# A change to a kernel

A Trainium2 kernel in raw Bass. Each change is traced through the code before it is run; then its result is given, and at the end why.

## The inputs

From the reference program:

~~~python
kernel_name = 'mk_gnn_resnorm_d4_gnn_r32_dee1c2'
~~~

The reference program's inputs, by name, type and shape:

~~~text
x: float32 [3125, 256]
src: int32 [53125]
dst: int32 [53125]
edge_attr_8: float32 [53125, 8]
edge_type_16: int32 [53125]
edge_weight: float32 [53125]
L0_gnn_W: float32 [256, 256]
L0_gnn_b: float32 [256]
L1_gnn_Wq: float32 [256, 256]
L1_gnn_Wk: float32 [256, 256]
L1_gnn_Wv: float32 [256, 256]
L1_gnn_Wo: float32 [256, 256]
L2_gnn_relvectors: float32 [16, 256]
L2_gnn_w_ih: float32 [768, 256]
L2_gnn_w_hh: float32 [768, 256]
L2_gnn_b_ih: float32 [768]
L2_gnn_b_hh: float32 [768]
L3_gnn_W1: float32 [256, 128]
L3_gnn_b1: float32 [128]
L3_gnn_W2: float32 [128, 64]
L3_gnn_b2: float32 [64]
L3_gnn_fc1_w: float32 [64, 128]
L3_gnn_fc1_b: float32 [128]
L3_gnn_fc2_w: float32 [128, 256]
L3_gnn_fc2_b: float32 [256]
~~~

## The kernel

This version passes the check below. Parts that the changes do not touch are left out, as marked.

~~~python
from contextlib import ExitStack
import concourse.bass as bass
from concourse import mybir
F32 = mybir.dt.float32
I32 = mybir.dt.int32
BF16 = mybir.dt.bfloat16
F16 = mybir.dt.float16
ALU = mybir.AluOpType
ACT = mybir.ActivationFunctionType
AX = mybir.AxisListType
ET = mybir.EngineType
P = 128
# ... lines 13 to 29 left out
class Link:
# ... lines 31 to 44 left out
    def end(self):
        assert self.turn is None or self.n == self.per_turn, (self.n, self.per_turn)
class Step:
    def __init__(self, base, off):
        self.base, self.off = base, off
    def __mul__(self, k):
        return Step(self.base * k, self.off * k)
    def __add__(self, k):
        return self.base + (self.off + k)
    def __sub__(self, k):
        return self + -k
def ds(start, n):
    return bass.ds(start.base + start.off if isinstance(start, Step) else start, n)
def column(ap, t, width=1, first=0, n=1):
    if isinstance(t, int):
        return ap[:, t * width + first:t * width + first + n]
    return ap[:, t.off * width + first:][:, bass.ds(t.base * width, n)]
# ... lines 62 to 81 left out
def gnn_kernel(nc, x, src, dst, edge_attr, edge_type, edge_weight, w0, b0, wq, wk, wv, wo, rel,
               w_ih, w_hh, b_ih, b_hh, w1, b1, w2, b2, fc1_w, fc1_b, fc2_w, fc2_b, out, debug=None):
    N, D = x.shape
# ... lines 85 to 90 left out
    EC = E // P
    EREST = E - EC * P
    T = -(-(-(-E // P) + NB - 1) // GRP) * GRP
    TURNS = T // U
    NG = NB // GT
    NK = NB * NG
    assert NB % GT == 0 and NK <= P
    T2 = -(-(-(-E // P) + NK - 1) // U) * U
    T2H = T2 // 2
    assert T2H <= 512
    SCALE = float(DH) ** 0.5
    assert D == 256 and H * GRP == P and EREST < P
    tab_rec = nc.dram_tensor("tab_rec", (E + P, RECW), I32, kind="Internal").ap()
    MW = D + 2
    tab_m = nc.dram_tensor("tab_m", (E + P, MW), F32, kind="Internal").ap()
    tab_k = nc.dram_tensor("tab_k", (NB * P, D), F32, kind="Internal").ap()
    tab_v = nc.dram_tensor("tab_v", (NB * P, D), F32, kind="Internal").ap()
    tab_c = nc.dram_tensor("tab_c", (NK, 1), F32, kind="Internal").ap()
    tab_A = nc.dram_tensor("tab_A", (NG, NB, P, GW), F32, kind="Internal").ap()
    with ExitStack() as ctx:
        def sb(name, shape, dt=F32):
            return ctx.enter_context(nc.sbuf_tensor(name, shape, dt))
        def sem(name):
            return ctx.enter_context(nc.semaphore(name))
        X = sb("X", [P, NB * D])
        ACCW = D + H + NREL
        acc = sb("acc", [P, NB * ACCW])
        Q = sb("Q", [P, NB * D])
        S = sb("S", [P, T * H])
        rec = sb("rec", [P, T * RECW], I32)
        recf = rec[:, :].bitcast(F32)
        rec3 = rec[:, :].rearrange("p (t c) -> p t c", c=RECW)
        recf3 = recf.rearrange("p (t c) -> p t c", c=RECW)
        NWT = 10 + 2 * (3 * D // P)
        WT = sb("WT", [P, 2, NWT * P])
        W1 = sb("W1", [P, 2, D1])
        W2 = sb("W2", [P, D2])
        FC1 = sb("FC1", [D2, DF])
        FC2 = sb("FC2", [P, D])
        REL = sb("REL", [NREL, D])
# ... lines 131 to 139 stand in the diff
        AB = Gf[:, 0:NA * GW].rearrange("p (r n) -> p r n", n=GW)
        BH = (EC + 1) // 2
        b_ohs = Gf[:, D + NREL:].bitcast(BF16)[:, 0:BH * NB].rearrange("p (t s) -> p t s", s=NB)
        b_ohg = Gf[:, D + NREL:].bitcast(BF16)[:, BH * NB:BH * (NB + NG)].rearrange("p (t g) -> p t g", g=NG)
# ... lines 144 to 149 stand in the diff
        srci = sb("srci", [P, T + U], I32)
        posi = sb("posi", [P, T + U], I32)
        gru = sb("gru", [P, 4 * D])
        prod = gru[:, :].rearrange("p (s n) -> p s n", s=4)
        small_t = gru[:, 0:T]
        sg_row = gru[0:1, T:2 * T]
        epsb = sb("epsb", [P, 1])
        ident = sb("ident", [P, P])
        ones = sb("ones", [P, P])
        iota_i = workf[:, 0:512].bitcast(I32)
        iota_f = sb("iota_f", [P, 512])
        dstl = sb("dstl", [P, T])
        rows4 = sb("rows4", [1, 4 * T], I32)
        bs_row = [rows4[:, 0:T], rows4[:, T:2 * T]]
        as_row = [rows4[:, 2 * T:3 * T], rows4[:, 3 * T:4 * T]]
        b_first = rows4[:, T:T + T2]
        b_k = rows4[:, T + T2:T + 2 * T2]
        b_end = rows4[:, T + 2 * T2:T + 2 * T2 + NK]
        kz = rows4[:, T:T + 2 * T2]
        kz3 = kz.rearrange("p (t c) -> p t c", c=2)
        assert 2 * T2 + NK <= 3 * T
        tile_end = sb("tile_end", [1, NB], I32)
        tz = gru[0:1, 0:2 * T].bitcast(I32)
        tz3 = tz.rearrange("p (t c) -> p t c", c=2)
        bcol = sb("bcol", [P, 6])
        offs = sb("offs", [P, T])
        cnt = sb("cnt", [P, NB])
        cntn = [sb(f"cntn{k}", [P, NB]) for k in range(2)]
        place = sb("place", [P, NB])
        triP = sb("triP", [P, P])
        small = sb("small", [P, 16])
        smalli = sb("smalli", [P, 4], I32)
        tri = sb("tri", [NB, NB])
        past = workf[0:NB, 512:512 + T]
        dinv = sb("dinv", [P, NB])
        A = sb("A", [P, D])
        AT = sb("AT", [P, 2, P])
        XS = sb("XS", [P, D])
        XT = sb("XT", [P, 2, P])
        Y = sb("Y", [P, D])
        KV = sb("KV", [P, 2 * D])
        off = sb("off", [P, 4, 4])
        XT2 = oh[:, 0:2, :]
# ... lines 193 to 197 left out
        assert NB * P + 4 * GW <= T * RECW and D2 + D1 <= D
# ... lines 199 to 213 left out
        ms = sb("ms", [P, P])
# ... lines 215 to 225 left out
        assert MAXW + GROUPS * P <= NB * D
# ... lines 227 to 230 left out
        scores4 = Q[0:H, tail:tail + 2 * T].rearrange("p (a g t) -> p a g t", a=2, t=GRP)
# ... lines 232 to 234 left out
        apart, broken = KV[0:H, 0:T], ohT[:, :, :].rearrange("p r n -> p (r n)")[0:H, 0:T]
        way = acc[0:H, tail + 2 * T:tail + 3 * T]
        assert tail + 2 * T <= NB * D and tail + 3 * T <= NB * ACCW and 2 * T <= 4 * WW and T <= 4 * P
# ... lines 238 to 261 left out
        assert o2 + U * P // 2 <= T * H
# ... lines 263 to 269 left out
        def s_(name):
            if name not in block_sems:
                block_sems[name] = sem(name)
            return block_sems[name]
        ld_w, ld_x, ld_e = s_("ld_w"), s_("ld_x"), s_("ld_e")
        blank, consts = s_("blank"), s_("consts")
        wt_t, wt_c = s_("wt_t"), s_("wt_c")
        recs_done, rec_out = s_("recs_done"), s_("rec_out")
        rec_in = [s_(f"rec_in{k}") for k in range(2)]
        assert T % CH == 0
        v_set, pe_set = s_("v_set"), s_("pe_set")
        tabs = s_("tabs")
        assert GROUPS % 2 == 0 and 4 * GROUPS * 4 <= 512
# ... lines 283 to 286 left out
        class Pass:
            def __init__(self, name, table, width):
# ... lines 289 to 291 left out
                self.oh = sem(name + "_oh") if name not in ("keys", "vals") else None
# ... lines 293 to 314 left out
        def settle(eng):
            eng.sem_inc(passed, 1)
# ... lines 317 to 321 left out
        def _(pool):
# ... lines 323 to 325 left out
            pool.memset(pick[:, :], 0.0).then_inc(blank, 1)
            pool.memset(ones[:, :], 1.0).then_inc(consts, 1)
# ... lines 328 to 334 left out
            pool.affine_select(out=pick[:, :], in_=pick[:, :], compare_op=ALU.not_equal, fill=1.0, base=0,
# ... lines 336 to 338 left out
            for t in range(T):
# ... lines 340 to 342 left out
                pool.wait_ge(pm.oh, t + 1)
# ... lines 344 to 356 left out
                for t in range(T):
                    pool.wait_ge(p.used, t + 1 + AHEAD - GR)
                    pool.indirect_dma_start(G[:, t % GR, :p.w], None, p.table,
                                            bass.IndirectOffsetOnAxis(ap=srci[:, t:t + 1], axis=0)
                                            ).then_inc(p.rows[t % GR], 16)
            gathers(pk, tabs, 16 * 2 * NB)
            gathers(pv, tabs, 16 * 2 * NB)
            pool.wait_ge(pv.added, T + PR)
            pool.iota(iota_w, [[1, GW]], base=0, channel_multiplier=0).then_inc(s_("b_iota"), 1)
            pool.wait_ge(s_("b_iota"), 1)
            pool.tensor_copy(iota_h, iota_w).then_inc(s_("b_iota"), 1)
            pool.wait_ge(b_stg, NK)
            for k in range(SLOTS):
                pool.wait_ge(b_out[k], out_base + 16 * len(range(k, NK, SLOTS)))
            def chunks(n):
                for i in range(n * NK, (n + 1) * NK):
                    if i >= NA:
                        pool.wait_ge(ab_used, i - NA + 1)
                    pool.dma_start(AB[:, i % NA, :], tab_A[i % NK // NB, i % NB]).then_inc(ab_in[i % NA], 16)
            chunks(0)
            chunks(1)
            chunks(2)
        class Tiles:
            def __init__(self, eng, k):
                self.eng, self.k, self.held = eng, k, None
            def at(self, t, r):
                if r % U == 0:
                    self.held = loaded(self.eng, bs_row[self.k], t, NB - 1)
                return self.held[r % U]
        @block.sync
        def _(sp):
            sp.wait_ge(v_set, 1)
            nx = (NB - 1) * P
            sp.dma_start(X[:, 0:(NB - 1) * D].rearrange("p (b n) -> p b n", n=D),
                         x[0:nx, :].rearrange("(b p) n -> p b n", p=P)).then_inc(ld_x, 16)
            sp.dma_start(X[0:NLAST, (NB - 1) * D:NB * D], x[nx:N, :]).then_inc(ld_x, 16)
            for to, of in ((in_dst, dst), (in_src, src), (in_typ, edge_type), (in_w, edge_weight)):
                sp.dma_start(to[:, 0:EC], of[0:EC * P].rearrange("(p t) -> p t", t=EC)).then_inc(ld_e, 16)
                sp.dma_start(to[0:EREST, EC:EC + 1],
                             of[EC * P:E].rearrange("(p t) -> p t", t=1)).then_inc(ld_e, 16)
# ... lines 397 to 402 stand in the diff
            sp.dma_start(tab_rec[EC * P:E, :], recs[0:EREST, EC, :]).then_inc(rec_out, 16)
            sp.dma_start(tab_rec[E:E + P, :], padr[:, :]).then_inc(rec_out, 16)
            sp.wait_ge(s_("pad_m"), 1)
            sp.dma_start(tab_m[E:E + P, :], G[:, 0, 0:MW]).then_inc(rec_out, 16)
            sp.wait_ge(rec_out, 64)
            sp.wait_ge(v_set, 3)
            for c in range(T // CH):
                if c > 1:
                    sp.wait_ge(rec_in[c % 2], 16 * CH * (c // 2))
                for t in range(c * CH, (c + 1) * CH, U):
                    first = loaded(ET.SP, as_row[0], t, E)
                    for u in range(U):
                        sp.dma_start(column(rec, t + u, RECW, 0, RECW), tab_rec[bass.ds(first[u], P), :]
                                     ).then_inc(rec_in[c % 2], 16)
            sp.wait_ge(s_("b_cnt"), 1)
            sp.dma_start(tab_c.rearrange("(s g) o -> s (g o)", g=NG), bcol[0:NB, 0:NG]).then_inc(b_cc, 16)
            sp.wait_ge(b_cc, 16)
            sp.dma_start(bcol[0:NK, 5:6], tab_c).then_inc(b_cc, 16)
            for r in range(GR):
                sp.wait_ge(pm.rows[r], 16 * (T // GR))
            with sp.Fori(0, TURNS) as i:
                first = loaded(ET.SP, as_row[1], Step(i * U, 0), E)
                for u in range(0, U, 2):
                    sp.wait_ge(p0.used, i * U + (u + 1 + AHEAD - U))
                    sp.dma_start(G[:, u, 0:MW], tab_m[bass.ds(first[u], P), :]).then_inc(p0.rows[u], 16)
            def store(ready, table, of):
                with sp.Fori(0, NB) as b:
                    sp.wait_ge(ready, b + 1)
                    for tb, o in zip(table, of):
                        sp.dma_start(tb[ds(b * P, P), :], o).then_inc(tabs, 16)
            store(s_("n1_kv"), (tab_k, tab_v), (KV[:, 0:D], KV[:, D:2 * D]))
            sp.wait_ge(s_("b_rows"), 1)
            with sp.Fori(0, 512 // U) as i:
                first = loaded(ET.SP, b_first, Step(i * U, 0), E)
                for u in range(U):
                    sp.dma_start(pairs(Step(i * U, u)), tab_m[bass.ds(first[u], P), D:MW]).then_inc(b_in, 16)
            for t in range(512, T2, U):
                first = loaded(ET.SP, b_first, t, E)
                for u in range(U):
                    sp.dma_start(pairs(t + u), tab_m[bass.ds(first[u], P), D:MW]).then_inc(b_in, 16)
            for k in range(NK):
                sp.wait_ge(b_stg, k + 1)
                sp.dma_start(tab_A[k % NG, k // NG], AB[:, k % SLOTS, :]).then_inc(b_out[k % SLOTS], 16)
            for g in range(NG):
                sp.wait_ge(s_("n5_done"), g + 1)
                full = GT if g < NG - 1 else GT - 1
                at, to = g * GW, g * GT
                sp.dma_start(out[at:at + full * P, :].rearrange("(b p) n -> p b n", p=P),
                             X[:, to * D:(to + full) * D].rearrange("p (b n) -> p b n", n=D)).then_inc(s_("out"), 16)
            sp.dma_start(out[nx:N, :], X[0:NLAST, (NB - 1) * D:NB * D]).then_inc(s_("out"), 16)
            sp.wait_ge(s_("out"), 16 * (NG + 1))
        WMATS = [(w0, D), (wq, D), (wk, D), (wv, D), (wo, D), (w_ih, 3 * D), (w_hh, 3 * D)]
        WCOL = {}
        o = 0
        for n, (_, r) in zip(("w0", "wq", "wk", "wv", "wo", "ih", "hh"), WMATS):
            WCOL[n] = o
            o += r
        @block.scalar
        def _(act):
            r = 0
            for w, n in WMATS:
                act.dma_start(wnat[:, r:r + n // P, :], w.rearrange("(r p) n -> p r n", p=P)).then_inc(ld_w, 16)
                r += n // P
            act.dma_start(W1[:, :, :], w1.rearrange("(c p) n -> p c n", p=P)).then_inc(ld_w, 16)
            act.dma_start(W2[:, :], w2).then_inc(ld_w, 16)
# ... lines 468 to 473 stand in the diff
                act.dma_start(bcols[0:b.shape[0], k:k + 1], b.rearrange("(p o) -> p o", o=1)).then_inc(ld_w, 16)
            for r in range(NWT):
                act.wait_ge(wt_t, r + 1)
                act.copy(WT[:, :, r * P:(r + 1) * P],
                         PS[r % 4][:, 0:2 * P].rearrange("p (c n) -> p c n", c=2)).then_inc(wt_c, 1)
            def norm_std(name):
                def stage(b, r, turn):
                    act.wait_ge(s_("var"), b + (NORMS.index(name) * NB + 1))
                    act.activation(mv[:, 2:3], mv[:, 1:2], ACT.Sqrt, bias=epsb[:, 0:1]).then_inc(s_("std"), 1)
                return stage
            def turned(name):
                def stage(t, r, turn):
                    act.wait_ge(s_(name + "_ohT"), t + 1)
                    act.wait_ge(s_(name + "_sel"), t + (1 + U - 4))
                    act.copy(ohT[:, r % 4, :], PS[r % 2][:, 0:P]).then_inc(s_(name + "_ohTc"), 1)
                return stage
            act.wait_ge(s_("places"), 1)
            act.sem_inc(s_("send_ohTc"), 2)
            staged(act, T, U, (0, turned("send")))
            def clear(k):
                return act.mul(PS[4 + k % SLOTS][:, 0:D], iota_f[:, 0:D], 0.0)
            act.wait_ge(pm.added, T + PR)
            for k in range(SLOTS):
                clear(k).then_inc(p0.added, 1)
            act.wait_ge(s_("take_tab"), 1)
            for k in range(NB):
                ended = act.value_load(tile_end[:, k:k + 1], min_val=0, max_val=T)
                act.wait_ge(p0.used, ended + AHEAD)
                act.copy(acc[:, k * ACCW:k * ACCW + D], PS[4 + k % SLOTS][:, 0:D]).then_inc(s_("take_in"), 1)
                act.wait_ge(s_("take_in"), k + 1)
                clear(k).then_inc(p0.added, 1)
            def n1_sums(b, r, turn):
                settle(act)
                act.copy(A[:, :], acc[:, ds(b * ACCW, D)]).then_inc(s_("n1_a"), 1)
            def n1_sums_turned(b, r, turn):
                act.wait_ge(s_("n1_aT"), b + 1)
                wait_old(act, s_("n1_h"), b)
                act.copy(AT[:, :, :], PS[0][:, 0:D].rearrange("p (c n) -> p c n", c=2)).then_inc(s_("n1_aTc"), 1)
            def n1_rows_turned(b, r, turn):
# ... lines 513 to 515 left out
            def n1_out(b, r, turn):
                act.wait_ge(s_("n1_qkv"), b + 1)
                act.mul(Q[:, ds(b * D, D)], PS[3][:, 0:D], SCALE).then_inc(s_("n1_q"), 1)
# ... lines 519 to 530 left out
            act.sem_inc(s_("keys_ohTc"), 2)
# ... lines 532 to 535 left out
            act.copy(Q[:, 0:MAXW], acc[:, 0:MAXW]).then_inc(s_("m_kept"), 1)
            act.copy(Q[:, MAXW:MAXW + GROUPS * P], acc[:, MAXW:MAXW + GROUPS * P]).then_inc(s_("m_kept"), 1)
# ... lines 538 to 567 left out
            act.sem_inc(b_ev, SLOTS)
# ... lines 569 to 586 left out
            for i in range(7):
                n = min(512, NB * P - 512 * i)
                act.wait_ge(s_("db"), i + 1)
                act.activation(DB[:, 512 * i:512 * i + n], PS[i][:, 0:n], ACT.Sqrt, bias=ones[:, 0:1]
# ... lines 591 to 613 left out
                act.activation(n4b[:, 1, :], n4b[:, 0, :], ACT.Relu, bias=bcols[:, 0:1]).then_inc(s_("n4_a"), 1)
            def n5_std(g):
                act.wait_ge(s_("n5_var"), g + 1)
                act.activation(lnmv[:, :, 2], lnmv[:, :, 1], ACT.Sqrt, bias=epsb[:, 0:1]).then_inc(s_("n5_std"), 1)
            for g in range(NG):
                act.wait_ge(s_("n5_t"), 2 * g + 2)
                if g > 0:
                    act.wait_ge(s_("n5_f2"), g)
                act.activation(n5b[:, 1, :], n5b[:, 0, :], ACT.Relu, bias=bcols[0:D2, 1:2]).then_inc(s_("n5_a"), 1)
                if g > 0:
                    n5_std(g - 1)
            n5_std(NG - 1)
        @block.tensor
        def _(pe):
            pe.wait_ge(consts, 6)
            pe.wait_ge(ld_w, 16 * 22)
            for r in range(NWT):
                if r >= 4:
                    pe.wait_ge(wt_c, r - 3)
                pe.transpose(PS[r % 4][:, 0:P], wnat[:, r, 0:P], ident[:, :])
                pe.transpose(PS[r % 4][:, P:2 * P], wnat[:, r, P:2 * P], ident[:, :]).then_inc(wt_t, 1)
            for k in range(2):
                pe.wait_ge(s_("v_cnt"), k + 1)
                pe.matmul(PS[5][0:NB, 0:1], cntn[k][:, :], ones[:, 0:1], start=True, stop=True).then_inc(pe_set, 1)
                pe.wait_ge(s_("v_nt"), 2 * k + 1)
                pe.matmul(PS[5][0:NB, 8:9], tri[:, :], small[0:NB, 1:2], start=True, stop=True).then_inc(pe_set, 1)
                pe.wait_ge(s_("v_nt"), 2 * k + 2)
                pe.wait_ge(wt_c, NWT)
                pe.matmul(PS[6][0:1, 0:T], ones[0:NB, 0:1], past, start=True, stop=True)
                pe.matmul(PS[7][0:1, 0:T], small[0:NB, 2:3], past, start=True, stop=True)
                pe.matmul(PS[7][0:1, T:T + NB], small[0:NB, 3:4], ident[0:NB, 0:NB], start=True, stop=True)
                pe.matmul(PS[4][:, 0:T], ones[0:NB, :], past, start=True, stop=True).then_inc(pe_set, 1)
            pe.wait_ge(v_set, 3)
            pe.matmul(PS[4][:, 0:NB], triP[:, :], cntn[1][:, :], start=True, stop=True)
            pe.matmul(PS[5][:, 0:NB], ones[:, :], cntn[1][:, :], start=True, stop=True).then_inc(pe_set, 1)
            for half in range(2):
                pe.wait_ge(s_("b_ohs"), half + 1)
                for c in range(BH):
                    last = pe.matmul(PS[3][0:NB, 0:NG], b_ohs[:, c, :], b_ohg[:, c, :],
                                     start=(half == 0 and c == 0), stop=(half == 1 and c == BH - 1))
# ... lines 654 to 660 stand in the diff
                    last = pe.matmul(ps, aT[:, c, :], WT[:, c, c0:c0 + n],
                                     start=(start and c == 0), stop=(stop and c == 1))
                return last
            def turn2(ps, a):
                pe.transpose(ps[:, 0:P], a[:, 0:P], ident[:, :])
                return pe.transpose(ps[:, P:2 * P], a[:, P:2 * P], ident[:, :])
            def take():
                pe.sem_inc(p0.used, AHEAD)
                pe.wait_ge(s_("take_tab"), 1)
                for t in range(T):
                    r = t % U
                    if r == 0:
                        _, at = nc.values_load_multi_w_load_instructions(
                            tz[:, 2 * t:2 * (t + U)], engines=[ET.PE], min_val=0, max_val=512 * (SLOTS + 3),
                            skip_runtime_bounds_check_because="both columns are clamped when the table is made",
                            bass_reorder=False)
                    tile, slot = at[2 * r:2 * r + 2]
                    pe.wait_ge(p0.added, tile & 255)
                    pe.wait_ge(p0.oh, t + 1)
                    settle(pe)
                    pe.wait_ge(p0.rows[r], p0.base[r] + t // U * 16 + 16)
                    pe.matmul(PSA[:, bass.ds(slot, D)], oh[:, r, :], G[:, r, 0:D], start=False, stop=True,
                              skip_group_check=True).then_inc(p0.used, 1)
            def dense(n, g, feats, banks, free, extra, hook):
                for s in range(NB):
                    i = (n * NG + g) * NB + s
                    pe.wait_ge(ab_in[i % NA], in_base[i % NA] + 16 * (i // NA + 1))
                    for c, of in enumerate(feats):
                        w = of(s).shape[-1]
                        for h, (at, to) in enumerate(((0, CUT), (CUT, GW))):
                            if s == 0:
                                free(2 * c + h)
                            last = pe.matmul(PS[banks + 2 * c + h][0:w, 0:to - at], of(s), AB[:, i % NA, at:to],
                                             start=(s == 0), stop=(s == NB - 1))
                    last.then_inc(ab_used, 1)
                    if s == 0:
                        extra()
                    if s == 6:
                        hook()
            def itself(of, w, g, banks):
                for j in range(GT):
                    ps = PS[banks + (j >= 3)][0:w, (j - 3 * (j >= 3)) * P:(j - 3 * (j >= 3) + 1) * P]
                    pe.matmul(ps, of(g * GT + j), ident[:, :], start=False, stop=False)
            def turns(name):
                def stage(t, r, turn):
                    pe.wait_ge(s_(name + "_1h"), t + 1)
                    pe.wait_ge(s_(name + "_ohTc"), t + 1)
                    pe.transpose(PS[r % 2][:, 0:P], oh[:, r, :], ident[:, :]).then_inc(s_(name + "_ohT"), 1)
                return stage
            tiles = Tiles(ET.PE, 0)
            def pick_rows(t, r, turn):
                tile = tiles.at(t, r)
                pe.wait_ge(s_("send_ohTc"), t + 3)
                pe.wait_ge(pm.added, t + 1)
                pe.matmul(PS[4 + r % PR][:, 0:D], ohT[:, r % 4, :], X[:, ds(tile * D, D)],
                          start=True, stop=True).then_inc(s_("send_sel"), 1)
            pe.wait_ge(s_("places"), 1)
            pe.wait_ge(ld_x, 32)
            pe.sem_inc(s_("send_sel"), U)
            staged(pe, T, U, (1, turns("send")), (0, pick_rows))
            take()
            pe.wait_ge(s_("b_v"), 1)
            pe.matmul(PS[0][0:NK, 0:1], triP[0:NK, 0:NK], bcol[0:NK, 0:1], start=True, stop=True).then_inc(s_("b_pe"), 1)
            pe.wait_ge(s_("b_v"), 2)
            for c in range(2):
# ... lines 726 to 731 stand in the diff
                turn2(PS[0], A).then_inc(s_("n1_aT"), 1)
            def n1_w0(b, r, turn):
                pe.wait_ge(s_("n1_aTc"), b + 1)
                wait_old(pe, s_("n1_y"), b - 1)
                ps = PS[(1, 5)[r]][:, 0:D]
                bias(ps, "b0", D)
                times(ps, AT, "w0", 0, D, False).then_inc(s_("n1_h"), 1)
            def n1_turn_rows(b, r, turn):
                pe.wait_ge(s_("n1_ln"), b + 1)
                wait_old(pe, s_("n1_xTc"), b)
                turn2(PS[2], XS).then_inc(s_("n1_xT"), 1)
            def n1_qkv(b, r, turn):
                pe.wait_ge(s_("n1_xTc"), b + 1)
                wait_old(pe, s_("n1_q"), b)
                wait_old(pe, s_("n1_kv"), b)
                times(PS[3][:, 0:D], XT, "wq", 0, D, True)
                times(PS[4][:, 0:D], XT, "wk", 0, D, True)
                times(PS[4][:, D:2 * D], XT, "wv", 0, D, True).then_inc(s_("n1_qkv"), 1)
            staged(pe, NB, 2, (1, n1_qkv), (3, n1_w0), (4, n1_turn_sums), (2, n1_turn_rows))
            pe.wait_ge(s_("n1_kv"), NB)
            def pick_queries(t, r, turn):
                tile = tiles.at(t, r % U)
                pe.wait_ge(s_("keys_ohTc"), t + 3)
                pe.wait_ge(pk.used, t + (1 + AHEAD - PR))
                pe.matmul(PS[4 + r % PR][:, 0:D], ohT[:, r % 4, :], Q[:, ds(tile * D, D)],
                          start=True, stop=True).then_inc(s_("keys_sel"), 1)
            def turn_scores(g):
                pe.wait_ge(s_("m_sg"), 2 * g + 2)
                if g > 0:
                    pe.wait_ge(s_("m_Tc"), 2 * g)
                pe.transpose(PS[2][:, 0:P], sg[:, :], ident[:, :])
                pe.transpose(PS[3][:, 0:P], dg[:, :], ident[:, :]).then_inc(s_("m_T"), 1)
            def keys_groups(t, r, turn):
                if r == 4 and turn > 0:
                    turn_scores(turn - 1)
            turn_keys = turns("keys")
            pe.sem_inc(s_("keys_sel"), U)
            piped(T, (1, lambda t, r, turn: turn_keys(t, r % U, t // U)), (0, pick_queries), (0, keys_groups), size=GRP)
            turn_scores(GROUPS - 1)
            pe.wait_ge(s_("m_near"), GROUPS + 1)
            pe.sem_inc(pv.used, AHEAD)
# ... lines 773 to 775 left out
            pe.matmul(PS[4][0:H, 0:T], ones[0:1, 0:H], prod_row, start=True, stop=True).then_inc(s_("m_far"), 1)
# ... lines 777 to 786 left out
            def sum_values(t, r, turn):
# ... lines 788 to 795 left out
                pe.matmul(PS[4 + r % PR][:, 0:D], oh[:, r % U, :], work[:, r % 4, 0:D], start=True, stop=True)
                pe.matmul(PS[4 + r % PR][:, D:WW], oh[:, r % U, :], shares[:, turn % 2, r, :], start=True, stop=True
# ... lines 798 to 825 left out
            for c in range(2):
                last = pe.matmul(PS[c][:, 0:T2H], ones[0:1, :], kf[:, c * T2H:(c + 1) * T2H], start=True, stop=True)
# ... lines 828 to 830 left out
                last = pe.matmul(PS[k][:, :], ohs[:, 0, :], ohd[:, 0, 0:512], start=True, stop=True)
            last.then_inc(s_("b_zero"), 1)
            pe.sem_inc(b_step, U)
            for t in range(T2):
                if t % U == 0:
                    _, at = nc.values_load_multi_w_load_instructions(
                        kz[:, 2 * t:2 * (t + U)], engines=[ET.PE], min_val=0, max_val=1024 * (SLOTS - 1),
                        skip_runtime_bounds_check_because="both columns are clamped when the table is made",
                        bass_reorder=False)
                k, slot = at[2 * (t % U):2 * (t % U) + 2]
                pe.wait_ge(b_ev, k & 255)
                pe.wait_ge(b_oh, t * 2 + 2)
                settle(pe)
                pe.matmul(PSA[:, bass.ds(slot, GH)], ohs[:, t % U, :], ohd[:, t % 4, 0:GH],
                          start=False, stop=True, skip_group_check=True)
                pe.matmul(PSA[:, bass.ds(slot + 512, GH)], ohs[:, t % U, :], ohd[:, t % 4, GH:GW],
                          start=False, stop=True, skip_group_check=True).then_inc(b_step, 1)
            pe.wait_ge(b_ev, SLOTS + NK)
            def x_part(c):
                return lambda s: X[:, s * D + c * P:s * D + (c + 1) * P]
            def h_part(at, w):
                return lambda s: Q[:, s * D + at:s * D + at + w]
            for g in range(NG):
                def relations():
                    for c in range(2):
                        for h, (at, to) in enumerate(((0, CUT), (CUT, GW))):
                            pe.matmul(PS[4 * (g % 2) + 2 * c + h][:, 0:to - at], REL[:, c * P:(c + 1) * P],
                                      cT[:, g * GW + at:g * GW + to], start=False, stop=False)
                def evicted(k):
                    if g > 1:
                        pe.wait_ge(dn_ev, 4 * (g - 2) + k + 1)
                dense(0, g, (x_part(0), x_part(1)), 4 * (g % 2), evicted, relations, lambda: None)
            pe.wait_ge(dn_ev, 4 * NG)
            for i in range(7):
                n = min(512, NB * P - 512 * i)
                pe.matmul(PS[i][:, 0:n], ones[0:NREL, :], cT[:, 512 * i:512 * i + n], start=True, stop=True
                          ).then_inc(s_("db"), 1)
            def n3_gates(b, r, turn):
                pe.wait_ge(s_("n3_aTc"), b + 1)
# ... lines 870 to 876 stand in the diff
                times(nn[:, 0:D], at, "ih", 2 * D, D, False)
                bias(nn[:, D:2 * D], "hh", D, 2 * D)
                times(nn[:, D:2 * D], xt, "hh", 2 * D, D, False).then_inc(s_("n3_g"), 1)
            def n3_turn_in(b, r, turn):
                if b > 1:
                    pe.wait_ge(s_("n3_aTc"), b - 1)
                turn2(PS[r], X[:, b * D:(b + 1) * D]).then_inc(s_("n3_aT"), 1)
            def n3_turn_rows(b, r, turn):
                pe.wait_ge(s_("n3_ln"), b + 1)
                wait_old(pe, s_("n3_xTc"), b)
                turn2(PS[5], XS).then_inc(s_("n3_xT"), 1)
            def n3_w1(b, r, turn):
                pe.wait_ge(s_("n3_xTc"), b + 1)
                wait_old(pe, s_("n3_h"), b)
                for c in range(2):
                    last = pe.matmul(PS[2][:, 0:D1], XT2[:, c, :], W1[:, c, :],
                                     start=(c == 0), stop=(c == 1))
                last.then_inc(s_("n3_h1"), 1)
            pe.wait_ge(s_("db_s"), 7)
            piped(NB, (3, n3_gates), (4, n3_turn_in), (2, n3_turn_rows), (1, n3_w1))
            pe.wait_ge(s_("n3_h"), NB)
            def n4(g):
                pe.wait_ge(s_("n4_a"), g + 1)
                if g > 0:
                    pe.wait_ge(s_("n4_h"), g)
                for j in range(GT):
                    last = pe.matmul(PS[4][:, j * D2:(j + 1) * D2], n4b[:, 1, j * P:(j + 1) * P], W2[:, :],
                                     start=True, stop=True)
                last.then_inc(s_("n4_h2"), 1)
            def n5(g):
                pe.wait_ge(s_("n5_a"), g + 1)
                if g > 0:
                    pe.wait_ge(s_("n5_y"), GT * g)
                for j in range(GT):
                    last = pe.matmul(PS[4 + j // 2][:, j % 2 * D:(j % 2 + 1) * D], n5b[:, 1, j * P:(j + 1) * P], W12,
                                     start=True, stop=True)
                last.then_inc(s_("n5_f2"), 1)
            for n, at, w, taken, after in ((1, 0, D1, "n4_t", n4), (2, D1, D2, "n5_t", n5)):
                for g in range(NG):
                    def scaled(k):
                        if g > 1:
                            pe.wait_ge(s_(taken), 2 * (g - 2) + k + 1)
                    dense(n, g, (h_part(at, w),), 2 * (g % 2), scaled,
                          lambda: itself(h_part(at, w), w, g, 2 * (g % 2)),
                          lambda: after(g - 1) if g > 0 else None)
                after(NG - 1)
                if n == 1:
                    pe.wait_ge(s_("n4_h"), NG)
        @block.vector
        def _(dve):
            lk = s_("v_link")
            link = Link(dve, lk)
            NOEDGE = 1 << 20
            link(dve.memset(in_dst[:, EC:EC + 1], NOEDGE))
            link(dve.memset(in_src[:, EC:EC + 1], NOEDGE))
            link(dve.memset(in_typ[:, EC:EC + 1], 0))
            link(dve.memset(in_w[:, EC:EC + 1], 0.0))
            link(dve.memset(in_att[:, EC * H:(EC + 1) * H], 0.0))
            link(dve.memset(padr[:, :], 0))
# ... lines 936 to 941 stand in the diff
            link(dve.tensor_copy(recsf[:, :, R_DST], in_dst))
            link(dve.tensor_copy(recsf[:, :, R_TYPE], in_typ))
            link(dve.tensor_copy(recsf[:, :, R_W], in_w))
            dve.tensor_copy(recsf[:, :, R_BIAS:], in_att.rearrange("p (t h) -> p t h", h=H)).then_inc(recs_done, 1)
            dve.wait_ge(recs_done, 1)
            for k, field in ((0, in_dst), (1, in_src)):
                link(dve.tensor_copy(in_it, field))
                link(dve.tensor_scalar(in_it, in_it, 7, None, ALU.arith_shift_right))
                link(dve.tensor_copy(tile_of, in_it))
                for b in range(NB):
# ... lines 952 to 957 stand in the diff
                dve.wait_ge(pe_set, 3 * k + 1)
                link(dve.tensor_scalar(smalli[0:NB, 0:1], PS[5][0:NB, 0:1], float(P - 1), None, ALU.add))
                link(dve.tensor_scalar(smalli[0:NB, 1:2], smalli[0:NB, 0:1], 7, None, ALU.arith_shift_right))
                link(dve.tensor_copy(small[0:NB, 1:2], smalli[0:NB, 1:2]))
                dve.scalar_tensor_tensor(small[0:NB, 2:3], small[0:NB, 1:2], float(-P), PS[5][0:NB, 0:1],
                                         ALU.mult, ALU.add).then_inc(s_("v_nt"), 1)
                dve.wait_ge(pe_set, 3 * k + 2)
                dve.wait_ge(consts, 6)
                link(dve.tensor_copy(small[0:NB, 3:4], PS[5][0:NB, 8:9]))
                dve.tensor_scalar(past, iota_f[0:NB, 0:T], small[0:NB, 3:4], None, ALU.is_ge
                                  ).then_inc(s_("v_nt"), 1)
                dve.wait_ge(pe_set, 3 * k + 3)
                link(dve.tensor_scalar(bs_row[k][:, :], PS[6][0:1, 0:T], float(NB - 1), None, ALU.min))
                link(dve.scalar_tensor_tensor(sg_row[:, :], iota_f[0:1, 0:T], float(P), PS[7][0:1, 0:T],
                                              ALU.mult, ALU.add))
                link(dve.tensor_scalar(as_row[k][:, :], sg_row[:, :], float(E), None, ALU.min))
                link(dve.tensor_copy(tile_end[:, :], PS[7][0:1, T:T + NB]))
                link(dve.tensor_scalar((dstl, offs)[k][:, :], PS[4][:, 0:T], float(NB - 1), -float(P),
                                       ALU.min, ALU.mult))
            dve.sem_inc(v_set, 2)
            dve.wait_ge(pe_set, 7)
            link(dve.tensor_copy(cnt[:, :], PS[5][:, 0:NB]))
            link(dve.tensor_tensor_scan(place[:, :], ones[:, 0:NB], cnt[:, :], -1.0, ALU.mult, ALU.add))
            link(dve.tensor_tensor(place[:, :], place[:, :], cnt[:, :], ALU.subtract))
            link(dve.tensor_tensor(place[:, :], place[:, :], PS[4][:, 0:NB], ALU.add))
            link(dve.memset(ones_t, 1.0))
            link(dve.memset(pos, 0.0))
            for b in range(NB):
                link(dve.tensor_scalar(junk, tile_of, float(b), None, ALU.is_equal))
                link(dve.tensor_tensor_scan(run_to, ones_t, junk, place[:, b:b + 1], ALU.mult, ALU.add))
                link(dve.tensor_tensor(run_to, run_to, junk, ALU.mult))
                link(dve.tensor_tensor(pos, pos, run_to, ALU.add))
            dve.tensor_copy(recs[:, :, R_POS], pos).then_inc(recs_done, 1)
            link(dve.tensor_scalar(bcol[:, 0:NG], iota_f[:, 0:NG], float(GW), None, ALU.mult))
            for half in range(2):
                if half:
                    dve.wait_ge(s_("b_pe"), 1)
                cols = slice(half * BH, (half + 1) * BH)
                dve.tensor_tensor(b_ohs, iota_f[:, None, 0:NB].to_broadcast([P, BH, NB]),
# ... lines 997 to 1002 left out
                dve.sem_inc(s_("b_ohs"), 1)
# ... lines 1004 to 1006 left out
            link(dve.tensor_tensor(bcol[0:NB, 0:NG], bcol[0:NB, 0:NG], bcol[0:NB, 1:NG + 1], ALU.subtract))
            dve.sem_inc(s_("b_cnt"), 1)
            dve.wait_ge(v_set, 3)
            link(dve.memset(posi[:, T:], 0))
            def places(c):
# ... lines 1012 to 1023 left out
                dve.sem_inc(s_("places"), 1)
            places(0)
            def onehot(ready):
                def stage(t, r, turn):
                    dve.tensor_scalar(oh[:, r % U, :], iota_f[:, 0:P], column(dstl, t), None,
# ... lines 1029 to 1039 left out
            def norm(name, b, lkn, to):
# ... lines 1041 to 1045 left out
                return dve.tensor_scalar(to, Y[:, :], mv[:, 0:1], mv[:, 3:4], ALU.subtract, ALU.mult)
            def message(t, r, turn):
# ... lines 1048 to 1052 left out
                dve.tensor_scalar(G[:, r, D:MW], column(recf, t, RECW, R_SRC, 2),
                                  1.0, None, ALU.mult).then_inc(pm.oh, 1)
# ... lines 1055 to 1057 left out
            dve.sem_inc(pm.added, PR)
            piped(T, (4, onehot(s_("send_1h"))), (0, message), (0, next_places), size=GR)
            dve.wait_ge(pm.oh, T)
# ... lines 1061 to 1065 left out
            dve.sem_inc(s_("take_tab"), 1)
            def onehot_src(t, r, turn):
                dve.wait_ge(p0.rows[r], turn * 16 + (p0.base[r] + 16))
                dve.wait_ge(p0.used, t + (AHEAD + 1 - U))
                dve.tensor_scalar(oh[:, r, :], iota_f[:, 0:P], G[:, r, D:D + 1], column(offs, t), ALU.subtract,
                                  ALU.is_equal).then_inc(p0.oh, 1)
# ... lines 1072 to 1097 left out
            dve.sem_inc(s_("b_rows"), 1)
            dve.sem_inc(s_("n1_free"), 1)
            k1 = s_("n1_link")
            def n1_rows(b, r, turn):
# ... lines 1102 to 1108 left out
                dve.sem_inc(s_("n1_ln"), 1)
# ... lines 1110 to 1135 left out
            def group_maxima(g):
# ... lines 1137 to 1146 left out
                dve.sem_inc(s_("m_near"), 1)
# ... lines 1148 to 1157 left out
            dve.sem_inc(pk.used, AHEAD)
            dve.sem_inc(s_("keys_red"), 4)
# ... lines 1160 to 1163 left out
            dve.sem_inc(s_("m_near"), 1)
# ... lines 1165 to 1192 left out
            dve.sem_inc(s_("m_carry"), 1)
# ... lines 1194 to 1197 left out
            def softmax(g):
                nodes, best = turned_nodes(Q, g)[:, 1:P + 1], maxima(Q, g)
# ... lines 1200 to 1207 left out
                dve.tensor_tensor(sT[:, :], S[:, g * P:(g + 1) * P], ms[:, :], ALU.subtract).then_inc(s_("p_x"), 1)
# ... lines 1209 to 1225 left out
            dve.sem_inc(pv.added, PR)
# ... lines 1227 to 1262 left out
            dve.sem_inc(s_("b_v"), 2)
# ... lines 1264 to 1268 left out
            dve.sem_inc(s_("b_v"), 1)
# ... lines 1270 to 1291 left out
            def n3_rows(b, r, turn):
# ... lines 1293 to 1299 left out
                ln(dve.tensor_tensor(Y[:, :], xb, gru[:, 2 * D:3 * D], ALU.subtract))
# ... lines 1301 to 1309 left out
            def n3_features(b, r, turn):
                dve.wait_ge(s_("n3_h1"), b + 1)
                dve.tensor_scalar(Q[:, ds(b * D, D1)], PS[2][:, 0:D1], dinv[:, ds(b, 1)], None, ALU.mult
                                  ).then_inc(s_("n3_h"), 1)
            piped(NB, (2, n3_rows), (1, n3_features))
            q3 = Q[:, :].rearrange("p (b d) -> p b d", d=D)
# ... lines 1316 to 1334 left out
            def n5_rows(g):
# ... lines 1336 to 1347 left out
                dve.sem_inc(s_("n5_var"), 1)
                dve.wait_ge(s_("n5_std"), g + 1)
                link2(dve.reciprocal(lnmv[:, :, 3], lnmv[:, :, 2]))
                for j in range(GT):
                    link2.put(dve.tensor_scalar(xs[j], xs[j], lnmv[:, j, 0:1], lnmv[:, j, 3:4], ALU.subtract,
                                                ALU.mult))
                link2.join()
                dve.sem_inc(s_("n5_done"), 1)
# ... lines 1356 to 1379 left out
~~~

## The check

Each version is built for the chip and then run in the instruction-level simulator with its race detector on. The run must end, and the outputs must be finite and agree with the reference within bounds. A version can fail by a data race, a semaphore race, a deadlock, NaN or inf, wrong values, a read of memory that it has not written, or a refusal by the build. The simulator fills memory that was never written with NaN and refuses most reads of bytes that still belong to an earlier tile.

## Change 1, to the kernel above

~~~diff
--- before.py
+++ after.py
@@ -131,9 +131,13 @@
         BO = {"ih": 0, "hh": 0, "b0": 0, "fc2": D, "fc1": 2 * D, "b1": 2 * D + DF, "b2": 0}
         BP = {"ih": 0, "hh": 1, "b0": 2, "fc2": 2, "fc1": 2, "b1": 2, "b2": 3}
         assert 2 * D + DF + D1 == 3 * D
-        brow = sb("brow", [4, 3 * D])
-        pick = sb("pick", [4, 4 * P])
         bcols = sb("bcols", [P, 3])
+        bsplit = sb("bsplit", [12, 3 * D], BF16)
+        bpick = sb("bpick", [12, 5 * P], BF16)
+        bpart = Q[0:4, 0:3 * (3 * D) // 2].bitcast(BF16).rearrange("p (k n) -> p k n", k=3)
+        brest = Q[0:4, 2048:2048 + 3 * D]
+        bcast = Q[0:4, 4096:4096 + 5 * P // 2].bitcast(BF16)
+        assert NWT * D >= 4096 + 5 * P // 2
         wnat = Q[:, 0:NWT * D].rearrange("p (r n) -> p r n", n=D)
         G = sb("G", [P, GR, D + NREL])
         Gf = G[:, :, :].rearrange("p r n -> p (r n)")
@@ -144,6 +148,8 @@
         assert 2 * BH == EC + 1 and BH * (NB + NG) <= 2 * (GR - 1) * (D + NREL)
         oh = sb("oh", [P, U, P])
         ohT = sb("ohT", [P, 4, P])
+        brow = oh[:, :, :].rearrange("p r n -> p (r n)")[0:4, 0:3 * D]
+        pick = ohT[:, :, :].rearrange("p r n -> p (r n)")[0:4, :]
         WW = D + H + NREL
         workf = sb("work", [P, 4 * WW])
         work = workf[:, :].rearrange("p (s n) -> p s n", s=4)
@@ -397,6 +403,10 @@
             sp.dma_start(in_att[:, 0:EC * H], edge_attr[0:EC * P, :].rearrange("(p t) h -> p (t h)", t=EC)
                          ).then_inc(ld_e, 16)
             sp.dma_start(in_att[0:EREST, EC * H:(EC + 1) * H], edge_attr[EC * P:E, :]).then_inc(ld_e, 16)
+            sp.wait_ge(s_("b_split"), 1)
+            for k in range(3):
+                sp.dma_start(bsplit[4 * k:4 * k + 4, :], bpart[:, k, :]).then_inc(s_("b_bias"), 16)
+                sp.dma_start(bpick[4 * k:4 * k + 4, :], bcast).then_inc(s_("b_bias"), 16)
             sp.wait_ge(recs_done, 2)
             sp.dma_start(tab_rec[0:EC * P, :].rearrange("(p t) c -> p t c", t=EC), recs[:, 0:EC, :]
                          ).then_inc(rec_out, 16)
@@ -468,6 +478,7 @@
             act.dma_start(FC1[:, :], fc1_w).then_inc(ld_w, 16)
             act.dma_start(FC2[:, :], fc2_w).then_inc(ld_w, 16)
             act.dma_start(REL[:, :], rel).then_inc(ld_w, 16)
+            act.wait_ge(v_set, 1)
             for n, b in (("b0", b0), ("ih", b_ih), ("hh", b_hh), ("fc1", fc1_b), ("fc2", fc2_b), ("b1", b1), ("b2", b2)):
                 act.dma_start(brow[BP[n]:BP[n] + 1, BO[n]:BO[n] + b.shape[0]], rows(b, b.shape[0])).then_inc(ld_w, 16)
             for k, b in enumerate((b1, b2, fc1_b)):
@@ -654,7 +665,8 @@
                 last.then_inc(s_("b_pe"), 1)
             def bias(ps, name, n, off=0):
                 k = BP[name]
-                pe.matmul(ps, pick[0:k + 1, k * P:(k + 1) * P], brow[0:k + 1, BO[name] + off:BO[name] + off + n], start=True, stop=False)
+                pe.matmul(ps, bpick[:, k * P:(k + 1) * P], bsplit[:, BO[name] + off:BO[name] + off + n],
+                          start=True, stop=False)
             def times(ps, aT, name, off, n, start, stop=True):
                 c0 = WCOL[name] + off
                 for c in range(2):
@@ -726,6 +738,7 @@
                 pe.matmul(PS[1 + c][0:1, 0:T2H], ones[0:NK, 0:1], S[0:NK, c * T2H:(c + 1) * T2H], start=True, stop=True)
                 pe.matmul(PS[4 + c][0:1, 0:T2H], bcol[0:NK, 1:2], S[0:NK, c * T2H:(c + 1) * T2H], start=True, stop=True)
             pe.matmul(PS[6][0:1, 0:NK], bcol[0:NK, 2:3], ident[0:NK, 0:NK], start=True, stop=True).then_inc(s_("b_pe"), 1)
+            pe.wait_ge(s_("b_bias"), 96)
             def n1_turn_sums(b, r, turn):
                 pe.wait_ge(s_("n1_a"), b + 1)
                 wait_old(pe, s_("n1_aTc"), b)
@@ -870,7 +883,7 @@
                 wait_old(pe, s_("n3_n"), b - 1)
                 rz, nn = PS[(3, 6)[r]], PS[(4, 7)[r]]
                 at, xt = RT[:, :, b * P:(b + 1) * P], (XT, AT)[r]
-                pe.matmul(rz[:, 0:2 * D], ones[0:2, :], brow[0:2, 0:2 * D], start=True, stop=False)
+                pe.matmul(rz[:, 0:2 * D], bpick[:, 4 * P:5 * P], bsplit[:, 0:2 * D], start=True, stop=False)
                 times(rz[:, 0:2 * D], at, "ih", 0, 2 * D, False, stop=False)
                 times(rz[:, 0:2 * D], xt, "hh", 0, 2 * D, False)
                 bias(nn[:, 0:D], "ih", D, 2 * D)
@@ -936,6 +949,7 @@
             link(dve.memset(padr[:, R_DST:R_DST + 1].bitcast(F32), float(NOEDGE)))
             link(dve.memset(epsb[:, :], EPS))
             link(dve.memset(dT[:, :], -1.0))
+            link(dve.memset(brow[:, :], 0.0))
             dve.memset(X[:, (NB - 1) * D:NB * D], 0.0).then_inc(v_set, 1)
             dve.wait_ge(ld_e, 160)
             link(dve.tensor_copy(recsf[:, :, R_SRC], in_src))
@@ -952,6 +966,15 @@
                     link(dve.tensor_scalar(junk, tile_of, float(b), None, ALU.is_equal, ALU.add,
                                            accum_out=cntn[k][:, b:b + 1]))
                 dve.sem_inc(s_("v_cnt"), 1)
+            dve.wait_ge(wt_t, NWT)
+            link(dve.tensor_copy(bpart[:, 0, :], brow[:, :]))
+            link(dve.tensor_tensor(brest, brow[:, :], bpart[:, 0, :], ALU.subtract))
+            link(dve.tensor_copy(bpart[:, 1, :], brest))
+            link(dve.tensor_tensor(brest, brest, bpart[:, 1, :], ALU.subtract))
+            link(dve.tensor_copy(bpart[:, 2, :], brest))
+            link(dve.tensor_copy(bcast[:, 0:4 * P], pick[:, :]))
+            link(dve.tensor_tensor(bcast[:, 4 * P:5 * P], pick[:, 0:P], pick[:, P:2 * P], ALU.add))
+            dve.sem_inc(s_("b_split"), 1)
             link(dve.memset(G[:, 0, :], float(NOEDGE)))
             dve.sem_inc(s_("pad_m"), 1)
             for k in range(2):
~~~

### Trace

1. Hunks in order.
 - (a) The `brow` [4,3D] and `pick` [4,4P] allocations go. `bsplit` [12,768] BF16 and `bpick` [12,640] BF16 arrive, with views `bpart`, `brest`, `bcast` in `Q[0:4]`.
 - (b) `brow` becomes a view of `oh`, `pick` a view of `ohT`.
 - (c) sync waits for `b_split`, then issues six DMAs on `b_bias`.
 - (d) scalar waits `v_set` 1 before the bias loads.
 - (e) `bias` uses `bpick`/`bsplit`.
 - (f) tensor waits `b_bias` 96 before node stage 1.
 - (g) the gate matmul uses `bpick[:, 4 * P:5 * P]`.
 - (h) vector zeroes `brow`.
 - (i) vector waits `wt_t` NWT, makes the split, signals `b_split`.

2. Shapes of (a). D is 256, P is 128, so NWT = 10 + 2*6 = 22 and `wnat` spans Q columns 0..5631. `bpart` takes 1152 fp32 columns, that is 2304 bf16, which divide as 3 x 768. `brest` takes 2048..2815. `bcast` takes 4096..4415, that is 640 bf16. The three are disjoint, and the assert asks 5632 >= 4416, which holds. Space shrinks: 3072 + 2048 bytes per partition leave, 1536 + 1280 arrive.

3. Shapes of (b). `pick` needs 512 columns and `ohT` has 4*128. `brow` needs 768 columns and `oh` has U*128, so U must be at least 6. The line giving U is left out. The separate ring of four for `ohT`, beside `t + (1 + U - 4)`, suggests a U above 4; a value of 8 gives 1024 columns. Nothing printed contradicts that.

4. Who writes `brow`, and is every byte written? Old matmuls took `brow[0:k+1]`; the new split reads all four rows. Row 3 holds only `b2`, so its remaining columns would be NaN without a fill. `link(dve.memset(brow[:, :], 0.0))` fills 4 x 768. Could the fill land after a bias load? The `v_set` increment rides on the X memset, which follows the linked `brow` memset. Scalar waits `act.wait_ge(v_set, 1)` before the first bias DMA. The fill is ordered provided `link` waits for its instruction; its body is left out, but the pattern `link(...)` then `dve.sem_inc(v_set, 2)` uses it as a completed wait.

5. Does the new scalar wait close a cycle? Vector reaches the X memset through memsets alone, with no wait printed before it. So `v_set` 1 arrives, scalar proceeds, and `ld_w` reaches 7 + 5 + 7 + 3 = 22 DMAs, matching `pe.wait_ge(ld_w, 16 * 22)`.

6. Does the vector wait on `wt_t` close one? Vector needs 22 transposes pairs. Tensor needs `consts` 6 from gpsimd, `ld_w` from scalar, and `wt_c` r-3 from scalar copies. For r=0..3 there is no `wt_c` wait; r=4 needs `wt_c` 1; r=21 needs 18. Scalar's copies wait only for `wt_t` r+1. None needs vector beyond `v_set` 1. Both `v_cnt` increments precede the new wait, and tensor's first matmul after the transposes waits for `v_cnt` 1, so that order is untouched.

7. Sync: `sp.wait_ge(s_("b_split"), 1)` stands before `recs_done` 2. Vector's route to `b_split` needs `ld_e` 160, issued by sync earlier in its stream, and `wt_t`. The second `recs_done` comes later on vector than `b_split`. Hence sync is not held by anything that it must itself supply afterwards. `pad_m` also follows `b_split` on vector and is awaited later on sync.

8. May vector write into Q while `wnat` is read? `bpart[:, 0, :]` overwrites `wnat` row blocks. The last `wt_t` increment sits on the second transpose of r=21; the Trainium skill's TensorE page says matmuls start and complete in program order, and a transpose is one, so all earlier reads of `wnat` are over. The loads into `wnat` finished before `ld_w` 352. Reads and writes are both ordered.

9. Are the split inputs visible to vector? `brow` loads count in `ld_w`, tensor waits on all of them, then raises `wt_t`, and vector waits on `wt_t` 22. `pick` is written by gpsimd; the line with its increment is left out. Old tensor code read it behind `consts` 6 as the printed wait, and the same wait precedes the transposes, so it is carried along the same chain.

10. Arithmetic. `bpart[0]` is bf16(b), `brest` = b - part 0, part 1 = bf16(brest), then the second remainder goes to part 2. Three 8-bit significands cover fp32's 24. Each vector instruction is linked, which matters because the VectorE page warns that a same-engine read after write needs a semaphore. All operands start at partition 0, in SBUF; `tensor_tensor` into bf16 already occurs with `b_ohs`.

11. Layout: `bsplit[4k+j]` holds part k of bias row j; `bpick[4k+j]` holds row j of `bcast`. For "b2", k=3, the weights are `bpick[:, 384:512]`, one at rows 3, 7, 11 and zero elsewhere, if `pick` is the block identity. The old code needed row k one and lower rows zero. Do higher rows hold zero? The fill 1.0 in `affine_select` over a zeroed `pick` with `not_equal` marks only one diagonal; its pattern line is left out, but one affine diagonal over four rows and four blocks, right for row k of every block, is the block identity. Result: part sum of row 3. The last 128 columns are block 0 plus block 1, giving rows 0 and 1, that is ih + hh, as `ones[0:2, :]` did.

12. Operands: 12 partitions, moving width at most 512, both bf16, output fp32 PSUM of one bank; `start=True` clears, and fp32 `times` accumulates with start False. The mixed input types across instructions meet only in fp32 PSUM.

13. `b_bias`: 2 DMAs x 3 trips x 16 = 96, awaited only at 96, so no partial count is used. Every printed `bias` call and the gate matmul come after that wait on tensor. Destinations 0:4, 4:8, 8:12 cover all 12 rows, and all 768 and 640 columns.

14. Do later writers hit the views? `Q` is next written in print by `act.mul(Q[:, ds(b * D, D)]...)`, behind `n1_qkv`, which tensor raises after `b_bias` 96; the DMA reads are over. `ohT` is written by scalar after `places`, which vector raises after the linked copies of `pick`. `oh` is written by vector's `onehot`, later on the same queue than the linked read of `brow`. The homes of `junk`, `run_to`, `pos`, `ones_t` are left out; if any lay in Q columns 0..1151 or 4096..4415 they would meet the sync DMAs, but no printed line puts them there.

15. Weighing. No printed place fails. The riskiest access is the sync DMA reading `bpart` and `bcast` in Q, closed against Q's reuse by `pe.wait_ge(s_("b_bias"), 96)`; next is the overwrite of `wnat`, closed by `dve.wait_ge(wt_t, NWT)`. The residue is a race with unseen scratch in Q or `oh`. The forecast is that the version passes.

Verdict before the run: it passes the check (chance of passing: 80 in 100).

### Result

The version passed the check. It also gave the right result on a Trainium2 chip.

## Why change 1 passed

A near version was refused by the build:

~~~text
AssertionError: ran out of SBUF while allocating tensor ms (dt.float32[128, 128]); need 512B, have 96B (base=229248, top=229344)
  line 1400, in kernel: gnn_kernel(nc, *args, out)
  line 220, in gnn_kernel: ms = sb("ms", [P, P])
  line 112, in sb: return ctx.enter_context(nc.sbuf_tensor(name, shape, dt))
~~~

From that version to this one:

~~~diff
--- before.py
+++ after.py
@@ -132,6 +132,4 @@
         BP = {"ih": 0, "hh": 1, "b0": 2, "fc2": 2, "fc1": 2, "b1": 2, "b2": 3}
         assert 2 * D + DF + D1 == 3 * D
-        brow = sb("brow", [4, 3 * D])
-        pick = sb("pick", [4, 4 * P])
         bcols = sb("bcols", [P, 3])
         bsplit = sb("bsplit", [12, 3 * D], BF16)
@@ -151,4 +149,6 @@
         oh = sb("oh", [P, U, P])
         ohT = sb("ohT", [P, 4, P])
+        brow = oh[:, :, :].rearrange("p r n -> p (r n)")[0:4, 0:3 * D]
+        pick = ohT[:, :, :].rearrange("p r n -> p (r n)")[0:4, :]
         WW = D + H + NREL
         workf = sb("work", [P, 4 * WW])
~~~

The tightest place is SBUF space. `bsplit` takes 3 * 256 * 2 = 1536 bytes per partition and `bpick` 5 * 128 * 2 = 1280, together 2816. What pays for them is the removal of `brow = sb("brow", [4, 3 * D])` and `pick = sb("pick", [4, 4 * P])`, 3072 + 2048 = 5120 bytes. A four-row tensor still costs its bytes on every partition.

The near version kept both allocations beside the new pair. The message says that `ms` needs 512 bytes and has 96, so it was 416 short. The only differing lines make `brow` a view of `oh` and `pick` a view of `ohT`. Dropping 5120 bytes puts the base at 224128 when `ms` is allocated, with 5216 free. That is the rule, from the message and the code.

Sharing needs lifetimes that do not overlap. `pick` is read by vector before `places` lets scalar write `ohT`; `brow` is read before vector's first one-hot goes into `oh`. In `Q`, `dve.wait_ge(wt_t, NWT)` holds the split until the transposes have read `wnat`, and `pe.wait_ge(s_("b_bias"), 96)` holds node stage 1 until all six copies land. No run shown removes those waits.

The trace in hindsight. The forecast was right. Step 2 decided the space question: 5120 bytes leave and 2816 arrive, a net saving of 2304. Steps 8, 13 and 14 closed the reuse of `wnat`, `Q`, `oh` and `ohT`. Recounted: 22 loads on `ld_w`, 6 * 16 = 96 on `b_bias`, and `bcast` ending at column 4415 all hold.



Step 3 rested on an unprinted U, step 4 on the unprinted body of `link`, steps 9 and 11 on the left-out `affine_select` pattern, and step 14 on unseen homes of `junk`, `run_to` and `pos`. The pass, with right values and no race reported, settles these doubts for the checker; the chip's right result adds the values.

To carry over. When a change adds SBUF tensors to a nearly full kernel, add up bytes per partition, counting few-row tensors at full cost. If old buffers become views to make room, check that their last read is ordered before the host buffer's first write.
